# A change to a kernel

A Trainium2 kernel in raw Bass. Each change is traced through the code before it is run; then its result is given, and at the end why.

## The inputs

From the reference program:

~~~python
kernel_name = 'mk_decoder_preln_d2_seqx_r4_b5cb97'
~~~

The reference program's inputs, by name, type and shape:

~~~text
x: float32 [8, 512, 256]
ctx_1024: float32 [8, 64, 256]
L0_attn_Wq: float32 [256, 256]
L0_attn_bq: float32 [256]
L0_attn_Wk: float32 [256, 256]
L0_attn_bk: float32 [256]
L0_attn_Wv: float32 [256, 256]
L0_attn_bv: float32 [256]
L0_attn_Wp: float32 [256, 256]
L0_attn_bp: float32 [256]
L0_xattn_Wq: float32 [256, 256]
L0_xattn_bq: float32 [256]
L0_xattn_Wk: float32 [256, 256]
L0_xattn_bk: float32 [256]
L0_xattn_Wv: float32 [256, 256]
L0_xattn_bv: float32 [256]
L0_xattn_Wo: float32 [256, 256]
L0_xattn_bo: float32 [256]
L0_ffn_w_gate: float32 [1024, 256]
L0_ffn_w_up: float32 [1024, 256]
L0_ffn_w_down: float32 [256, 1024]
L1_attn_w_qkv: float32 [256, 768]
L1_attn_b_qkv: float32 [768]
L1_attn_w_out: float32 [256, 256]
L1_attn_b_out: float32 [256]
L1_xattn_Wq: float32 [256, 256]
L1_xattn_bq: float32 [256]
L1_xattn_Wk: float32 [256, 256]
L1_xattn_bk: float32 [256]
L1_xattn_Wv: float32 [256, 256]
L1_xattn_bv: float32 [256]
L1_xattn_Wo: float32 [256, 256]
L1_xattn_bo: float32 [256]
L1_ffn_sg_w: float32 [512, 256]
L1_ffn_su_w: float32 [512, 256]
L1_ffn_sd_w: float32 [256, 512]
L1_ffn_router_w: float32 [8, 256]
L1_ffn_routing_bias: float32 [8]
L1_ffn_wg: float32 [8, 512, 256]
L1_ffn_wu: float32 [8, 512, 256]
L1_ffn_wd: float32 [8, 256, 512]
~~~

## The kernel

This version passes the check below. Parts that the changes do not touch are left out, as marked.

~~~python
from contextlib import ExitStack
import concourse.bass as bass
from concourse import mybir
F32 = mybir.dt.float32
F16 = mybir.dt.float16
BF16 = mybir.dt.bfloat16
U32 = mybir.dt.uint32
ALU = mybir.AluOpType
ACT = mybir.ActivationFunctionType
AX = mybir.AxisListType
B, T, D = 8, 512, 256
P = 128
NJ = T // P
NC = D // P
# ... lines 15 to 17 left out
BT = NJ * D
LN_EPS = 1e-5
WS = 256.0
# ... lines 21 to 26 left out
NLIN = D * len(LIN)
class Count:
# ... lines 29 to 35 left out
    def done(self):
# ... lines 37 to 39 left out
def tensors(nc, es, r):
    r.X = es.enter_context(nc.sbuf_tensor("X", [P, B * BT], F32))
# ... lines 42 to 44 left out
    r.wh = es.enter_context(nc.sbuf_tensor("wh", [P, NC, NLIN], F16))
    r.wl = es.enter_context(nc.sbuf_tensor("wl", [P, NC, NLIN], F16))
    r.ps = es.enter_context(nc.psum_tensor("ps", [P, 8 * BANK], F32))
def new_semaphore(nc, r, name):
    s = nc.alloc_semaphore(name=name)
    r.semaphores.append(s)
    return s
def end_phase(nc, r):
    nc.clear_and_free_semaphores(r.semaphores)
    r.semaphores = []
    nc.all_engine_barrier()
def banks(r, first, n=1):
    return r.ps[:, first * BANK:(first + n) * BANK]
def setup_phase(nc, r, d):
    with ExitStack() as es:
        stage = es.enter_context(nc.sbuf_tensor("stage", [P, NC, NLIN], F32))
        x_in = new_semaphore(nc, r, ("x_in"))
        w_in = new_semaphore(nc, r, ("w_in"))
        w_hi = new_semaphore(nc, r, ("w_hi"))
        w_lo = new_semaphore(nc, r, ("w_lo"))
        consts = new_semaphore(nc, r, ("consts"))
        block = es.enter_context(nc.Block())
        @block.sync
        def _(sp):
            for c in range(NC):
                sp.dma_start(stage[:, c, :], d["wlin"][c * P:(c + 1) * P, :]).then_inc(w_in, 16)
            for b in range(B):
                sp.dma_start(r.X[:, b * BT:(b + 1) * BT].rearrange("p (j c) -> p j c", c=D),
                             d["x"][b].rearrange("(j p) c -> p j c", p=P)).then_inc(x_in, 16)
            sp.wait_ge(x_in, 16 * B)
        @block.gpsimd
        def _(pool):
            pool.memset(r.ones[:], 1.0).then_inc(consts, 1)
            pool.memset(r.ident[:], 0.0).then_inc(consts, 1)
            pool.memset(r.identb[:], 0.0).then_inc(consts, 1)
            pool.wait_ge(consts, 3)
            for m in (r.ident, r.identb):
                pool.affine_select(out=m[:], in_=m[:], compare_op=ALU.not_equal, fill=1.0, base=0,
                                   pattern=[[-1, P]], channel_multiplier=1).then_inc(consts, 1)
        @block.scalar
        def _(act):
            act.wait_ge(w_in, 16 * NC)
            for c in range(NC):
                act.activation(r.wh[:, c, :], stage[:, c, :], ACT.Copy, scale=WS).then_inc(w_hi, 1)
        @block.vector
        def _(ve):
            for c in range(NC):
                ve.wait_ge(w_hi, c + 1)
                ve.scalar_tensor_tensor(out=r.wl[:, c, :], in0=stage[:, c, :], scalar=WS,
                                        in1=r.wh[:, c, :], op0=ALU.mult, op1=ALU.subtract).then_inc(w_lo, 1)
class Norm:
    def __init__(self, nc, es, tag, r):
        sb = lambda n, s: es.enter_context(nc.sbuf_tensor(f"{tag}_{n}", s, F32))
        sem = lambda n: new_semaphore(nc, r, (f"{tag}_{n}"))
        self.stats, self.mv = sb("stats", [P, NJ, 6]), sb("mv", [P, NJ, 2])
        self.var, self.rstd = sb("var", [P, NJ]), sb("rstd", [P, NJ])
        self.power, self.pad = sb("power", [P, NJ]), sb("pad", [P, 1])
        self.xn = sb("xn", [P, NJ, D])
        self.step, self.var_ready, self.rstd_ready = sem("norm_step"), sem("var_ready"), sem("rstd_ready")
# ... lines 104 to 118 left out
    def apply(self, ve, r, b, used=None):
# ... lines 120 to 126 left out
    def vector(self, ve, r, b, used=None):
# ... lines 128 to 151 left out
        last = nc.tensor.matmul(out, lhs, rhs, start=(n == 0), stop=(n == len(terms) - 1))
# ... lines 153 to 181 left out
def attention_phase(nc, r, d, layer, nb=B):
    binary = layer == 0
    tag = f"at{layer}"
    with ExitStack() as es:
        sb = lambda n, s, t=F32: es.enter_context(nc.sbuf_tensor(f"{tag}_{n}", s, t))
        sem = lambda n: new_semaphore(nc, r, f"{tag}_{n}")
# ... lines 188 to 204 left out
        if binary:
            stage = pexp[:, 0].rearrange("p a (c n) -> p a c n", c=2)[:, :, :, 0:D]
# ... lines 207 to 217 left out
        w_in, consts, mask_zero, w_abs, alpha_done, alpha_ready = (sem(n) for n in ("w_in", "consts", "mask_zero", "w_abs", "alpha_done", "alpha_ready"))
        zeroed, ones_in, step, xt_done, xh_ready, xl_ready = (sem(n) for n in ("zeroed", "ones_in", "step", "xt_done", "xh_ready", "xl_ready"))
# ... lines 220 to 248 left out
        block = es.enter_context(nc.Block())
# ... lines 250 to 370 left out
        def _(act):
# ... lines 372 to 384 left out
            def queries_keys(b, m, first=False):
# ... lines 386 to 388 left out
                scale = alpha[:, m, :] if binary else 1.0 / WS
# ... lines 390 to 415 left out
            def y_high(b, c, started):
# ... lines 417 to 419 left out
                bias, scale = (bv[:, c, :], alpha[:, 4 + c, :]) if binary else (0.0, 1.0)
# ... lines 421 to 449 left out
        def _(ve):
# ... lines 451 to 483 left out
            def max_low(b):
                ve.wait_ge(mh_ready, b + 1)
                ve.scalar_tensor_tensor(out=ml[:], in0=banks(r, MX[0])[0:H, :], scalar=-1.0 / MS, in1=mh[:], op0=ALU.mult, op1=ALU.subtract).then_inc(ml_ready, 1)
            def divide(b, j, started):
# ... lines 488 to 493 left out
                ve.tensor_tensor(y[:, j, :].rearrange("p (h e) -> p h e", e=DH), o[:, :, 0:DH],
                                 rec[:, j, :].unsqueeze(2).broadcast_to([P, H, DH]), ALU.mult).then_inc(y_ready, 1)
            def residual(b, half):
# ... lines 497 to 499 left out
                if binary:
                    ve.tensor_tensor(res.rearrange("p (j n) -> p j n", n=D), banks(r, TAIL).rearrange("p (j n) -> p j n", n=D),
                                     alpha_out[:].unsqueeze(1).broadcast_to([P, 2, D]), ALU.mult).then_inc(out_read, 1)
                    ve.wait_ge(out_read, 4 * b + 2 * half + 1)
                    ve.tensor_tensor(x, x, res, ALU.add).then_inc(out_read, 1)
                    ve.wait_ge(out_read, 4 * b + 2 * half + 2)
                else:
                    ve.scalar_tensor_tensor(out=x, in0=banks(r, TAIL), scalar=1.0 / WS, in1=x, op0=ALU.mult, op1=ALU.add).then_inc(out_read, 1)
                    ve.wait_ge(out_read, 2 * b + half + 1)
                ve.tensor_tensor(xj, xj, bias_out[:].unsqueeze(1).broadcast_to([P, 2, D]), ALU.add)
            def turn(b, p, before, after, after2):
# ... lines 511 to 513 left out
                for k in range(NMAIN):
# ... lines 515 to 518 left out
                    if after2 and k == NORM_AT:
                        norm.apply(ve, r, b + 2, lambda: ve.wait_ge(xt_done, 2 * (b + 2)))
# ... lines 521 to 533 left out
            norm.vector(ve, r, 1, lambda: ve.wait_ge(xt_done, 2))
# ... lines 535 to 545 left out
        def _(pe):
# ... lines 547 to 564 left out
            def transpose_x(b, c, started):
# ... lines 566 to 571 left out
                else:
                    pe.wait_ge(xl_ready, b * 2 + 1)
                for j in range(NJ):
                    last = nc.tensor.transpose(banks(r, TAIL)[:, j * P:(j + 1) * P], norm.xn[:, j, c * P:(c + 1) * P], r.ident[:])
                last.then_inc(xt_done, 1)
            def queries_keys(b, m):
                if m == 0:
                    pe.wait_ge(xl_ready, 2 * (b + 1))
# ... lines 580 to 663 left out
            def turn(b, p, before, after, after2):
                second = isinstance(b, int) and b == 1
# ... lines 666 to 692 left out
            project(1)
            for k in range(NMAX):
                maximum(0, 0, k)
            transpose_max(0)
            turns(pe, turn)
            for j in range(NJ):
                transpose_outputs(nb - 1, j, True)
            for c in range(NC):
# ... lines 701 to 716 stand in the diff
    tr = lambda a: np.ascontiguousarray(np.swapaxes(a, -1, -2))
    a = {"x": f["x"], "ctxT": np.ascontiguousarray(f["ctx_1024"].reshape(B * SKV, D).T)}
    a["w0"] = np.concatenate([tr(f[f"L0_attn_W{n}"]) for n in "qkvp"], axis=1)
    a["wlin"] = np.concatenate([tr(f[f"L0_xattn_W{n}"]) for n in "qkvo"] + [f["L1_attn_w_qkv"], f["L1_attn_w_out"]]
                               + [f[f"L1_xattn_W{n}"] for n in "qkvo"], axis=1)
    for n in "qkvp":
        a[f"a0_b{n}"] = f[f"L0_attn_b{n}"]
    a["a1_bqkv"], a["a1_bout"] = f["L1_attn_b_qkv"], f["L1_attn_b_out"]
    for n in "qkvo":
        a[f"x0_b{n}"], a[f"x1_b{n}"] = f[f"L0_xattn_b{n}"], f[f"L1_xattn_b{n}"]
    a["f_gate"], a["f_up"], a["f_down"] = tr(f["L0_ffn_w_gate"]), tr(f["L0_ffn_w_up"]), tr(f["L0_ffn_w_down"])
    for n, s, w in (("gate", "sg_w", "wg"), ("up", "su_w", "wu"), ("down", "sd_w", "wd")):
# ... lines 729 to 756 stand in the diff
    with ExitStack() as es:
        sb = lambda n, s, t=F32: es.enter_context(nc.sbuf_tensor(f"{tag}_{n}", s, t))
        sem = lambda n: new_semaphore(nc, r, (f"{tag}_{n}"))
        norm = Norm(nc, es, tag, r)
        ctx32, ctxh, ctxl = sb("ctx32", [P, NC, B * SKV]), sb("ctxh", [P, NC, B * SKV], F16), sb("ctxl", [P, NC, B * SKV], F16)
        k32, kh, kl = sb("k32", [P, NC, B * SKV]), sb("kh", [P, NC, B * SKV], F16), sb("kl", [P, NC, B * SKV], F16)
        v_all, vcur = sb("v_all", [SKV, B * D]), sb("vcur", [SKV, D])
        x32, xh, xl = sb("x32", [P, NC, T]), sb("xh", [P, NC, T], F16), sb("xl", [P, NC, T], F16)
        q32, qh, ql = sb("q32", [P, NC, T]), sb("qh", [P, NC, T], F16), sb("ql", [P, NC, T], F16)
        mx, nm, total, rec = sb("mx", [P, NJ]), sb("nm", [P, NJ]), sb("total", [P, NJ]), sb("rec", [P, NJ])
        e, pr, pt = sb("e", [P, NJ, SKV]), sb("pr", [P, NJ, SKV]), sb("pt", [SKV, T])
        z32, zh, zl = sb("z32", [P, NC, T]), sb("zh", [P, NC, T], F16), sb("zl", [P, NC, T], F16)
        bq, bk = sb("bq", [P, NC, 1]), sb("bk", [P, NC, 1])
        bv_row, bias_out = sb("bv_row", [SKV, D]), sb("bias_out", [P, D])
        (w_in, ctxh_ready, ctxl_ready, kps_done, x32_ready, kh_ready, kl_ready, vps_done, v_ready) = (
            sem(n) for n in ("w_in", "ctxh_ready", "ctxl_ready", "kps_done", "x32_ready", "kh_ready", "kl_ready", "vps_done", "v_ready"))
        (xt_done, xh_ready, xl_ready, q_done, q_ready, ql_ready, s_done, nm_ready, e_ready, p_ready, pt_done, pt_ready) = (
            sem(n) for n in ("xt_done", "xh_ready", "xl_ready", "q_done", "q_ready", "ql_ready", "s_done", "nm_ready", "e_ready", "p_ready", "pt_done", "pt_ready"))
        (vcur_ready, att_done, z_ready, zh_ready, zl_ready, out_done, step) = (
            sem(n) for n in ("vcur_ready", "att_done", "z_ready", "zh_ready", "zl_ready", "out_done", "step"))
        flat = lambda t: t[:].rearrange("p c t -> p (c t)")
        block = es.enter_context(nc.Block())
        def three(name, m0, m1, hi, lo):
            at = COL[f"x0{name}"]
            return [(w[:, c, at + m0:at + m1], c, part) for c in range(NC) for w, part in ((r.wh, hi), (r.wh, lo), (r.wl, hi))]
        @block.sync
        def _(sp):
            def const(dst, src):
                sp.dma_start(dst, src, allow_slow_non_contiguous=True).then_inc(w_in, 16)
            const(ctx32[:], d["ctxT"].rearrange("(c p) n -> p c n", p=P))
            const(bq[:], d["x0_bq"].rearrange("(c p) -> p c", p=P).unsqueeze(2))
            const(bk[:], d["x0_bk"].rearrange("(c p) -> p c", p=P).unsqueeze(2))
            const(bv_row[:], d["x0_bv"].partition_broadcast(SKV))
            const(bias_out[:], d["x0_bo"].partition_broadcast(P))
        @block.gpsimd
        def _(pool):
            norm.pool_start(pool)
            def low_q(b):
                pool.wait_ge(q_ready, b + 1)
                pool.tensor_tensor(ql[:], q32[:], qh[:], ALU.subtract).then_inc(ql_ready, 1)
            def turn(b, after):
                if after:
                    norm.pool(pool, b + 1)
                pool.wait_ge(zh_ready, b + 1)
                pool.tensor_tensor(zl[:], z32[:], zh[:], ALU.subtract).then_inc(zl_ready, 1)
                if after:
                    low_q(b + 1)
            norm.pool(pool, 0)
            low_q(0)
            with pool.Fori(0, nb - 1) as b:
                turn(b, True)
            turn(nb - 1, False)
        @block.scalar
        def _(act):
            act.wait_ge(w_in, 16 * 5)
            act.activation(ctxh[:], ctx32[:], ACT.Copy).then_inc(ctxh_ready, 1)
            act.wait_ge(kps_done, 1)
            for m in range(NC):
                act.activation(k32[:, m, :], banks(r, 2 + m), ACT.Identity, bias=bk[:, m, :], scale=1.0 / WS)
                last = act.activation(kh[:, m, :], banks(r, 2 + m), ACT.Identity, bias=bk[:, m, :], scale=1.0 / WS)
            last.then_inc(kh_ready, 1)
            def high_x(b):
                act.wait_ge(xt_done, b + 1)
                act.activation(flat(xh), banks(r, 0, 2), ACT.Copy).then_inc(xh_ready, 1)
            def queries(b):
                act.wait_ge(q_done, b + 1)
                for m in range(NC):
                    act.activation(q32[:, m, :], banks(r, 2 + m), ACT.Identity, bias=bq[:, m, :], scale=1.0 / WS)
                    last = act.activation(qh[:, m, :], banks(r, 2 + m), ACT.Identity, bias=bq[:, m, :], scale=1.0 / WS)
                last.then_inc(q_ready, 1)
            def turn(b, after):
                act.wait_ge(nm_ready, b + 1)
                for j in range(NJ):
                    last = act.activation(e[:, j, :], banks(r, 4)[:, j * SKV:(j + 1) * SKV], ACT.Exp, bias=nm[:, j:j + 1],
                                          scale=scale, accum_out=total[:, j:j + 1])
# ... lines 832 to 835 left out
                act.activation(pt[:], banks(r, 5)[0:SKV, :], ACT.Copy).then_inc(pt_ready, 1)
                act.wait_ge(z_ready, b + 1)
                act.activation(zh[:], z32[:], ACT.Copy).then_inc(zh_ready, 1)
                if after:
                    act.activation(flat(x32), banks(r, 0, 2), ACT.Copy).then_inc(x32_ready, 1)
                    queries(b + 1)
            high_x(0)
            act.wait_ge(xl_ready, 1)
            act.activation(flat(x32), banks(r, 0, 2), ACT.Copy).then_inc(x32_ready, 1)
# ... lines 845 to 849 left out
        def _(ve):
            ve.wait_ge(ctxh_ready, 1)
            ve.tensor_tensor(ctxl[:], ctx32[:], ctxh[:], ALU.subtract).then_inc(ctxl_ready, 1)
            ve.wait_ge(kh_ready, 1)
            ve.tensor_tensor(kl[:], k32[:], kh[:], ALU.subtract).then_inc(kl_ready, 1)
# ... lines 855 to 860 left out
            def low_x(b):
                ve.wait_ge(xh_ready, b + 1)
                ve.tensor_tensor(flat(xl), banks(r, 0, 2), flat(xh), ALU.subtract).then_inc(xl_ready, 1)
            def turn(b, after):
                steps = Count(3)
                ve.tensor_scalar(vcur[:], v_all[:, bass.ds(b * D, D)], 1.0, None, ALU.mult).then_inc(vcur_ready, 1)
# ... lines 867 to 869 left out
                ve.reduce_max(mx[:], banks(r, 4)[:, 0:NJ * SKV].rearrange("p (j s) -> p j s", s=SKV), AX.X).then_inc(step, 1)
                steps.up()
                ve.wait_ge(step, steps.at(b))
                ve.tensor_scalar(nm[:], mx[:], -scale, None, ALU.mult).then_inc(nm_ready, 1)
# ... lines 874 to 879 left out
                ve.tensor_tensor(pr[:], e[:], rec[:].unsqueeze(2).broadcast_to([P, NJ, SKV]), ALU.mult).then_inc(p_ready, 1)
# ... lines 881 to 884 left out
                ve.tensor_tensor(flat(z32), banks(r, 6, 2), flat(x32), ALU.add).then_inc(z_ready, 1)
                ve.wait_ge(out_done, b + 1)
                x = r.X[:, bass.ds(b * BT, BT)]
                ve.scalar_tensor_tensor(out=x, in0=banks(r, 6, 2), scalar=1.0 / WS, in1=x, op0=ALU.mult, op1=ALU.add).then_inc(step, 1)
# ... lines 889 to 899 left out
        def _(pe):
# ... lines 901 to 911 left out
            def transpose_x(b):
                pe.wait_ge(norm.xn_ready, b + 1)
                transpose_tiles(nc, r, norm.xn, 0).then_inc(xt_done, 1)
            def queries(b):
                pe.wait_ge(xl_ready, b + 1)
# ... lines 917 to 955 left out
def quant_ffn_phase(nc, r, d, nb=B):
    tag = "ff"
    FI = 1024
    NI = FI // P
    with ExitStack() as es:
        sb = lambda n, s, t=F32: es.enter_context(nc.sbuf_tensor(f"{tag}_{n}", s, t))
        sem = lambda n: new_semaphore(nc, r, (f"{tag}_{n}"))
        norm = Norm(nc, es, tag, r)
        NW = NC * FI
        stage = sb("stage", [P, 3, NW])
# ... lines 966 to 971 left out
        sg, h, hr, hq, ht = sb("sg", [P, 2, FI]), sb("h", [P, 2, FI]), sb("hr", [P, 2, FI]), sb("hq", [P, 2, FI], BF16), sb("ht", [P, 2, NI, P], BF16)
        hmax, hrec, hscale, hdq = sb("hmax", [P, NJ]), sb("hrec", [P, NJ]), sb("hscale", [P, NJ]), sb("hdq", [P, NJ])
        (w_in, magic_in, abs_ready, tot_done, mean_ready, step, wq_ready, xq_ready, xt_done, xqt_ready) = (
            sem(n) for n in ("w_in", "magic_in", "abs_ready", "tot_done", "mean_ready", "step", "wq_ready", "xq_ready", "xt_done", "xqt_ready"))
        (gate_done, up_done, sg_ready, h_ready, hscale_ready, hr_ready, hq_ready, htps_done, ht_ready, out_done, out_read) = (
            sem(n) for n in ("gate_done", "up_done", "sg_ready", "h_ready", "hscale_ready", "hr_ready", "hq_ready", "htps_done", "ht_ready", "out_done", "out_read"))
        token_step = sem("token_step")
        GATE, UP, DOWN, HT = 1, 3, 5, 7
        block = es.enter_context(nc.Block())
        @block.sync
        def _(sp):
            for n, w in enumerate(("f_gate", "f_up", "f_down")):
                k = NI if n == 2 else NC
                sp.dma_start(stage[:, n, :].rearrange("p (c n) -> p c n", c=k), d[w].rearrange("(c p) n -> p c n", p=P)).then_inc(w_in, 16)
        @block.gpsimd
        def _(pool):
            pool.memset(magic[:], MAGIC).then_inc(magic_in, 1)
            norm.pool_start(pool)
            norm.pool(pool, 0)
            def turn(b, p, before, after):
                for j in range(NJ):
                    if after and j == 1:
                        norm.pool(pool, b + 1)
                    pool.wait_ge(hr_ready, b * NJ + j + 1)
                    pool.tensor_tensor(hq[:, j % 2, :], hr[:, j % 2, :], magic[:].broadcast_to([P, FI]), ALU.subtract).then_inc(hq_ready, 1)
            staggered(pool, nb, turn)
        @block.scalar
        def _(act):
            act.wait_ge(w_in, 48)
            for n in range(3):
                last = act.activation(h[:].rearrange("p a b -> p (a b)"), stage[:, n, :], ACT.Abs, accum_out=rowsum[:, n:n + 1])
                last.then_inc(abs_ready, 1)
                act.wait_ge(abs_ready, n + 1)
            act.wait_ge(magic_in, 1)
            def keep_x(b):
                act.wait_ge(xt_done, b + 1)
                act.activation(xqt[:].rearrange("p c t -> p (c t)"), banks(r, 0).bitcast(BF16), ACT.Copy).then_inc(xqt_ready, 1)
            def squash(b, p, j):
                act.wait_ge(gate_done, b * NJ + j + 1)
                act.activation(sg[:, j % 2, :], banks(r, GATE, 2), ACT.Silu, scale=aq[:, p, 0, j:j + 1]).then_inc(sg_ready, 1)
            def turn(b, p, before, after):
                for j in range(NJ):
                    act.wait_ge(hscale_ready, b * NJ + j + 1)
                    act.activation(hr[:, j % 2, :], h[:, j % 2, :], ACT.Identity, bias=magic[:], scale=hscale[:, j:j + 1]).then_inc(hr_ready, 1)
                    if j < 2:
                        squash(b, p, j + 2)
                    elif after:
                        squash(b + 1, 1 - p, j - 2)
                    act.wait_ge(htps_done, b * NJ + j + 1)
                    act.activation(ht[:, j % 2].rearrange("p i t -> p (i t)"), banks(r, HT).bitcast(BF16), ACT.Copy).then_inc(ht_ready, 1)
                    if after and j == 1:
                        keep_x(b + 1)
            keep_x(0)
            squash(0, 0, 0)
            squash(0, 0, 1)
            staggered(act, nb, turn)
        @block.vector
        def _(ve):
# ... lines 1030 to 1073 left out
            def update(b, j):
                ve.wait_ge(out_done, b * NJ + j + 1)
                x = r.X[:, bass.ds(b * BT + j * D, D)]
                ve.scalar_tensor_tensor(out=x, in0=banks(r, DOWN + j % 2)[:, 0:D], scalar=hdq[:, j:j + 1], in1=x,
                                        op0=ALU.mult, op1=ALU.add).then_inc(out_read, 1)
# ... lines 1079 to 1145 left out
def cross1_phase(nc, r, d, nb=B):
    tag = "x1"
    with ExitStack() as es:
        sb = lambda n, s, t=F32: es.enter_context(nc.sbuf_tensor(f"{tag}_{n}", s, t))
        sem = lambda n: new_semaphore(nc, r, (f"{tag}_{n}"))
# ... lines 1151 to 1166 left out
        (w_in, consts, ctxh_ready, ctxl_ready, kps_done, kh_ready, kl_ready, vps_done, v_ready, ones_in, ksaved, kstacked) = (
            sem(n) for n in ("w_in", "consts", "ctxh_ready", "ctxl_ready", "kps_done", "kh_ready", "kl_ready", "vps_done", "v_ready", "ones_in", "ksaved", "kstacked"))
        (zeroed, xt_done, xh_ready, xl_ready, q_done, q_ready, ql_ready, saved, stacked, cur_ready, mxs_ready, mx_read, mt_done) = (
            sem(n) for n in ("zeroed", "xt_done", "xh_ready", "xl_ready", "q_done", "q_ready", "ql_ready", "saved", "stacked", "cur_ready", "mxs_ready", "mx_read", "mt_done"))
        (mh_ready, ml_ready, rows_in, st_ready, exp_done, av_done, ot_ready, ott_done, y_ready, yt_done, yh_ready, yl_ready, out_done, step) = (
            sem(n) for n in ("mh_ready", "ml_ready", "rows_in", "st_ready", "exp_done", "av_done", "ot_ready", "ott_done", "y_ready", "yt_done", "yh_ready", "yl_ready", "out_done", "step"))
# ... lines 1173 to 1175 left out
        block = es.enter_context(nc.Block())
# ... lines 1177 to 1180 left out
        def _(sp):
# ... lines 1182 to 1195 left out
            for par in range(2):
# ... lines 1197 to 1200 left out
                sp.dma_start(kst[64 * par + 48:64 * par + 50, :, own],
                             krow[:, 0:SKV].unsqueeze(1).broadcast_to([2, NP_ * B, SKV])).then_inc(kstacked, 16)
# ... lines 1203 to 1228 left out
        def _(pool):
            pool.memset(krow[:], MS).then_inc(consts, 1)
            pool.memset(nrow[:], 0.0).then_inc(consts, 1)
            pool.memset(kst[:], 0.0).then_inc(zeroed, 1)
            norm.pool_start(pool)
            def queries(b):
                norm.pool(pool, b)
                pool.wait_ge(q_ready, b + 1)
                pool.tensor_tensor(ql[:], q32[:], qh[:], ALU.subtract).then_inc(ql_ready, 1)
            with pool.Fori(0, nb) as b:
                queries(b)
        @block.scalar
        def _(act):
            act.wait_ge(w_in, 16 * 5)
            act.activation(ctxh[:], ctx32[:], ACT.Copy).then_inc(ctxh_ready, 1)
            act.wait_ge(kps_done, 1)
            for m in range(NC):
                act.activation(k32[:, m, :], banks(r, 2 + m), ACT.Identity, bias=bk[:, m, :], scale=1.0 / WS)
                last = act.activation(kh[:, m, :], banks(r, 2 + m), ACT.Identity, bias=bk[:, m, :], scale=1.0 / WS)
            last.then_inc(kh_ready, 1)
            def high_x(b):
                act.wait_ge(xt_done, b + 1)
                act.activation(flat(xh), banks(r, X_BANK, 2), ACT.Copy).then_inc(xh_ready, 1)
            def queries(b):
                act.wait_ge(q_done, b + 1)
                for m in range(NC):
                    act.activation(q32[:, m, :], banks(r, X_BANK + m), ACT.Identity, bias=bq[:, m, :], scale=1.0 / WS)
                    last = act.activation(qh[:, m, :], banks(r, X_BANK + m), ACT.Identity, bias=bq[:, m, :], scale=1.0 / WS)
                last.then_inc(q_ready, 1)
            def turn(b, p, before, after):
                if after:
                    high_x(b + 1)
                act.wait_ge(mt_done, b + 1)
                act.activation(mh[:], banks(r, AV)[0:H, :], ACT.Copy, scale=-1.0 / MS).then_inc(mh_ready, 1)
                if after:
                    queries(b + 1)
                for k in range(4):
                    act.wait_ge(st_ready, b * 4 + k + 1)
                    act.activation(pexp[:, 2 * k:2 * k + 2, :].rearrange("p i t -> p (i t)"), banks(r, PAIR[k % 2], 2), ACT.Exp, scale=DH ** -0.5).then_inc(exp_done, 1)
                act.wait_ge(yt_done, b + 1)
                act.activation(flat(yh), banks(r, PAIR[1], 2), ACT.Copy).then_inc(yh_ready, 1)
            high_x(0)
            queries(0)
            staggered(act, nb, turn)
        @block.vector
        def _(ve):
# ... lines 1275 to 1278 left out
            ve.memset(vblk[SKV:P, :, :, 32 + DH:32 + DH + 1], 1.0).then_inc(ones_in, 1)
            ve.wait_ge(ctxh_ready, 1)
            ve.tensor_tensor(ctxl[:], ctx32[:], ctxh[:], ALU.subtract).then_inc(ctxl_ready, 1)
            ve.wait_ge(kh_ready, 1)
            ve.tensor_tensor(kl[:], k32[:], kh[:], ALU.subtract).then_inc(kl_ready, 1)
# ... lines 1284 to 1292 left out
            ve.wait_ge(ones_in, 1)
            def low_x(b):
                ve.wait_ge(xh_ready, b + 1)
                ve.tensor_tensor(flat(xl), banks(r, X_BANK, 2), flat(xh), ALU.subtract).then_inc(xl_ready, 1)
            def maximum(b, j):
                ve.wait_ge(mxs_ready, b * NJ + j + 1)
                ve.reduce_max(mx[:, j, :].rearrange("p (par i) -> p i par", par=2), banks(r, PAIR[j % 2], 2).rearrange("p (i par s) -> p i par s", par=2, s=SKV), AX.X).then_inc(mx_read, 1)
            def turn(b, p, before, after):
                steps = Count(NJ + 1)
                ve.tensor_scalar(kcur[:], kst[:].rearrange("p (i b) s -> p i b s", b=B)[:, :, bass.ds(b, 1)].rearrange("p i o s -> p (i o) s"), 1.0, None, ALU.mult)
                ve.tensor_scalar(vcur[:], vblk[:, bass.ds(b, 1)].rearrange("p o i s -> p (o i) s"), 1.0, None, ALU.mult).then_inc(cur_ready, 1)
# ... lines 1304 to 1312 left out
                ve.scalar_tensor_tensor(out=ml[:], in0=banks(r, AV)[0:H, :], scalar=-1.0 / MS, in1=mh[:], op0=ALU.mult, op1=ALU.subtract).then_inc(ml_ready, 1)
# ... lines 1314 to 1318 left out
                for j in range(NJ):
# ... lines 1320 to 1324 left out
                    ve.tensor_tensor(y[:, j, :].rearrange("p (par i e) -> p i par e", par=2, e=DH), o[:, :, :, 0:DH],
                                     rec[:, j, :].rearrange("p (i par) -> p i par", par=2).unsqueeze(3).broadcast_to([P, NP_, 2, DH]), ALU.mult).then_inc(y_ready, 1)
                ve.wait_ge(yh_ready, b + 1)
                ve.tensor_tensor(flat(yl), banks(r, PAIR[1], 2), flat(yh), ALU.subtract).then_inc(yl_ready, 1)
                ve.wait_ge(out_done, b + 1)
                x = r.X[:, bass.ds(b * BT, BT)]
                ve.scalar_tensor_tensor(out=x, in0=banks(r, AV, 2), scalar=1.0 / WS, in1=x, op0=ALU.mult, op1=ALU.add).then_inc(step, 1)
# ... lines 1332 to 1341 left out
        def _(pe):
# ... lines 1343 to 1347 left out
            for s in range(B):
# ... lines 1349 to 1354 left out
            def transpose_x(b):
                pe.wait_ge(norm.xn_ready, b + 1)
                transpose_tiles(nc, r, norm.xn, X_BANK).then_inc(xt_done, 1)
            def queries(b):
                pe.wait_ge(xl_ready, b + 1)
# ... lines 1360 to 1402 left out
                    last.then_inc(ott_done, 1)
                pe.wait_ge(y_ready, NJ * (b + 1))
                transpose_tiles(nc, r, y, PAIR[1]).then_inc(yt_done, 1)
                pe.wait_ge(yl_ready, b + 1)
                for j in range(NJ):
                    last = product(nc, banks(r, AV, 2)[:, j * D:(j + 1) * D], [(part[:, c, j * P:(j + 1) * P], w) for w, c, part in three("o", 0, D, yh, yl)])
                last.then_inc(out_done, 1)
# ... lines 1410 to 1416 stand in the diff
    NW = NC * FI
    with ExitStack() as es0:
# ... lines 1419 to 1436 stand in the diff
            pairs = nb // 2
            assert NE % 2 == 1
            def experts(eng, expert):
                with eng.Fori(0, NE // 2) as k:
                    expert(2 * k, 0, True)
                    expert(2 * k + 1, 1, True)
# ... lines 1443 to 1461 stand in the diff
                        act.wait_ge(gu_done, n + 1)
                        act.activation(sg[:, i % 2, :], banks(r, GU[i % 2][0]), ACT.Silu, scale=1.0 / WS).then_inc(sg_ready, 1)
                        act.wait_ge(h_ready, n + 1)
                        act.activation(hh[:, par, i, :], h[:, par, i, :], ACT.Copy).then_inc(hh_ready, 1)
                        if then is not None and i < 3:
                            then(i)
                def expert(e, q, after):
                    with act.Fori(0, pairs - 1) as k:
                        squash(e, 2 * k + 1, 1)
                        squash(e, 2 * k + 2, 0)
# ... lines 1472 to 1488 stand in the diff
                        ve.wait_ge(sg_ready, n + 1)
                        ve.scalar_tensor_tensor(out=h[:, par, i, :], in0=banks(r, GU[i % 2][1]), scalar=1.0 / WS, in1=sg[:, i % 2, :],
                                                op0=ALU.mult, op1=ALU.mult).then_inc(h_ready, 1)
                        ve.wait_ge(hh_ready, n + 1)
# ... lines 1493 to 1517 stand in the diff
            def _(pe):
                gate, up = (lambda w, q, n=n: w[:, q, n, :].rearrange("p (c n) -> p c n", c=NC) for n in range(2))
                down = lambda w, q: w[:, q, 2, :].rearrange("p (c n) -> p c n", c=NI)
                nc.tensor.matmul(banks(r, 0)[:, 0:1], r.ones[:], r.ones[:, 0:1], start=True, stop=True).then_inc(down_done, 1)
                def gate_up(e, b, q, first=False):
                    for i in range(NI):
                        n = (e * nb + b) * NI + i
                        if i >= 2 or not first:
                            pe.wait_ge(h_ready, n - 1)
                        for w, bank in ((gate, GU[i % 2][0]), (up, GU[i % 2][1])):
                            m = slice(i * P, (i + 1) * P)
                            last = product(nc, banks(r, bank), [(w(part, q)[:, c, m], x[:, c, bass.ds(b * T, T)]) for c in range(NC)
                                                                for part, x in ((wh, xth), (wh, xtl), (wl, xth))])
                        last.then_inc(gu_done, 1)
                def project(e, b, par, q):
                    pe.wait_ge(hl_ready, (e * nb + b + 1) * NI)
                    for j in range(NJ):
                        t = slice(j * P, (j + 1) * P)
                        last = product(nc, banks(r, DN[par], 2)[:, j * D:(j + 1) * D],
                                       [(x[:, par, i, t], down(part, q)[:, i, :]) for i in range(NI) for x, part in ((hh, wh), (hl, wh), (hh, wl))])
                    last.then_inc(down_done, 1)
                def expert(e, q, after):
                    with pe.Fori(0, pairs - 1) as k:
                        gate_up(e, 2 * k + 1, q)
                        project(e, 2 * k, 0, q)
                        gate_up(e, 2 * k + 2, q)
                        project(e, 2 * k + 1, 1, q)
# ... lines 1545 to 1557 stand in the diff
        sb = lambda n, s, t=F32: es.enter_context(nc.sbuf_tensor(f"{tag}_{n}", s, t))
        sem = lambda n: new_semaphore(nc, r, (f"{tag}_{n}"))
        norm = Norm(nc, es, tag, r)
        xh, xl = sb("xh", [P, NC, T], F16), sb("xl", [P, NC, T], F16)
        w32, rwh, rwl = sb("w32", [P, NC, E]), sb("rwh", [P, NC, E], F16), sb("rwl", [P, NC, E], F16)
        bias, iota = sb("bias", [P, E]), sb("iota", [P, E])
        lg, pr = sb("lg", [P, NJ, E]), sb("pr", [P, NJ, E])
# ... lines 1565 to 1578 stand in the diff
                sp.dma_start(xth[:, :, bass.ds(b * T, T)], xh[:]).then_inc(kept, 16)
                sp.dma_start(xtl[:, :, bass.ds(b * T, T)], xl[:]).then_inc(kept, 16)
            sp.wait_ge(kept, 32 * nb + 16)
        @block.gpsimd
        def _(pool):
            for n in range(E):
                last = pool.memset(iota[:, n:n + 1], float(n))
            last.then_inc(iota_in, 1)
            norm.pool_start(pool)
            with pool.Fori(0, nb) as b:
                norm.pool(pool, b)
        @block.scalar
# ... lines 1591 to 1596 stand in the diff
                act.activation(flat(xh), banks(r, 0, 2), ACT.Copy).then_inc(xh_ready, 1)
                act.wait_ge(lg_ready, b + 1)
                act.activation(pr[:], lg[:], ACT.Sigmoid).then_inc(pr_ready, 1)
        @block.vector
        def _(ve):
            ve.wait_ge(rwh_ready, 1)
            ve.scalar_tensor_tensor(out=rwl[:], in0=w32[:], scalar=WS, in1=rwh[:], op0=ALU.mult, op1=ALU.subtract).then_inc(rwl_ready, 1)
            ve.memset(wts[:], 1.0 / WS).then_inc(ones_in, 1)
            ve.wait_ge(kept, 16)
            ve.wait_ge(ones_in, 1)
            ve.wait_ge(iota_in, 1)
            def logits(b):
                ve.wait_ge(xh_ready, b + 1)
                ve.tensor_tensor(flat(xl), banks(r, 0, 2), flat(xh), ALU.subtract).then_inc(xl_ready, 1)
                ve.wait_ge(lg_done, b + 1)
                ve.scalar_tensor_tensor(out=lg[:], in0=banks(r, 2)[:, 0:NJ * E].rearrange("p (j e) -> p j e", e=E), scalar=1.0 / WS,
                                        in1=bias[:].unsqueeze(1).broadcast_to([P, NJ, E]), op0=ALU.mult, op1=ALU.add).then_inc(lg_ready, 1)
            def turn(b, after):
# ... lines 1615 to 1618 left out
                ve.wait_ge(pr_ready, b + 1)
                ve.memset(pad[:], 0.0)
# ... lines 1621 to 1624 left out
                ve.tensor_tensor(total[:], top[:, :, 0:1], top[:, :, 1:2], ALU.add).then_inc(step, 1)
# ... lines 1626 to 1635 left out
                ve.scalar_tensor_tensor(out=share[:], in0=top[:, :, 0:2], scalar=1.0 / WS, in1=rec[:].broadcast_to([P, NJ, 2]),
                                        op0=ALU.mult, op1=ALU.mult).then_inc(step, 1)
                steps.up()
                ve.wait_ge(step, steps.at(b))
                for j in range(NJ):
                    for k in range(2):
                        ve.tensor_scalar(pick[:, k, j, :], iota[:], idxf[:, j, k:k + 1], share[:, j, k:k + 1], ALU.is_equal, ALU.mult).then_inc(step, 1)
                        steps.up()
                ve.wait_ge(step, steps.at(b))
                ve.tensor_tensor(wts[:, bass.ds(b * NJ * NE, NJ * NE)].rearrange("p (j e) -> p j e", e=NE)[:, :, 1:NE],
                                 pick[:, 0], pick[:, 1], ALU.add)
# ... lines 1647 to 1652 stand in the diff
            turn(nb - 1, False)
        @block.tensor
        def _(pe):
            pe.wait_ge(rwl_ready, 1)
            with pe.Fori(0, nb) as b:
                pe.wait_ge(norm.xn_ready, b + 1)
                transpose_tiles(nc, r, norm.xn, 0).then_inc(xt_done, 1)
                pe.wait_ge(xl_ready, b + 1)
                for j in range(NJ):
                    t = slice(j * P, (j + 1) * P)
                    last = product(nc, banks(r, 2)[:, j * E:(j + 1) * E],
                                   [(x[:, c, t], w[:, c, :]) for c in range(NC) for x, w in ((xh, rwh), (xl, rwh), (xh, rwl))])
                last.then_inc(lg_done, 1)
def kernel(**inputs):
# ... lines 1667 to 1676 left out
    out = nc.dram_tensor("out_dram", (B, T, D), F32, kind="ExternalOutput").ap()
    build(nc, d, out)
    r = _run(nc, [arrays], core_ids=[0])
    return r.results[0]["out_dram"]
~~~

## The check

Each version is built for the chip and then run in the instruction-level simulator with its race detector on. The run must end, and the outputs must be finite and agree with the reference within bounds. A version can fail by a data race, a semaphore race, a deadlock, NaN or inf, wrong values, a read of memory that it has not written, or a refusal by the build. The simulator fills memory that was never written with NaN and refuses most reads of bytes that still belong to an earlier tile.

## Change 1, to the kernel above

~~~diff
--- before.py
+++ after.py
@@ -701,16 +701,6 @@
                 transpose_y(nb - 1, c)
             for half in range(2):
                 output(nb - 1, half)
-def store_phase(nc, r, out, nb=B):
-    with ExitStack() as es:
-        stored = new_semaphore(nc, r, ("stored"))
-        block = es.enter_context(nc.Block())
-        @block.sync
-        def _(sp):
-            for b in range(nb):
-                sp.dma_start(out[b].rearrange("(j p) c -> p j c", p=P),
-                             r.X[:, b * BT:(b + 1) * BT].rearrange("p (j c) -> p j c", c=D)).then_inc(stored, 16)
-            sp.wait_ge(stored, 16 * nb)
 def layout(inp):
     import numpy as np
     f = {k: np.asarray(v) for k, v in inp.items()}
@@ -729,28 +719,24 @@
         a[f"m_{n}"] = np.concatenate([tr(f[f"L1_ffn_{s}"])[None], tr(f[f"L1_ffn_{w}"])])
     a["m_router"], a["m_bias"] = tr(f["L1_ffn_router_w"]), f["L1_ffn_routing_bias"]
     return a
-def build(nc, d, out, phases=("at0", "x0", "ff0", "at1", "x1", "moe"), nb=B):
+def build(nc, d, out):
     r = Core()
     r.semaphores = []
     with ExitStack() as es:
         tensors(nc, es, r)
         setup_phase(nc, r, d)
         end_phase(nc, r)
-        for p in phases:
-            if p == "at0":
-                attention_phase(nc, r, d, 0, nb)
-            if p == "at1":
-                attention_phase(nc, r, d, 1, nb)
-            if p == "x0":
-                cross0_phase(nc, r, d, nb)
-            if p == "ff0":
-                quant_ffn_phase(nc, r, d, nb)
-            if p == "x1":
-                cross1_phase(nc, r, d, nb)
-            if p == "moe":
-                experts_phase(nc, r, d, nb)
-            end_phase(nc, r)
-        store_phase(nc, r, out, nb)
+        attention_phase(nc, r, d, 0)
+        end_phase(nc, r)
+        cross0_phase(nc, r, d)
+        end_phase(nc, r)
+        quant_ffn_phase(nc, r, d)
+        end_phase(nc, r)
+        attention_phase(nc, r, d, 1)
+        end_phase(nc, r)
+        cross1_phase(nc, r, d)
+        end_phase(nc, r)
+        experts_phase(nc, r, d, out)
 def cross0_phase(nc, r, d, nb=B):
     tag = "x0"
     scale = float(D) ** -0.5
@@ -1410,7 +1396,7 @@
             transpose_x(0)
             queries(0)
             staggered(pe, nb, turn)
-def experts_phase(nc, r, d, nb=B):
+def experts_phase(nc, r, d, out, nb=B):
     E, FI = 8, 512
     NI = FI // P
     NE = E + 1
@@ -1419,18 +1405,28 @@
         wts = es0.enter_context(nc.sbuf_tensor("mo_wts", [P, B * NJ * NE], F32))
         xth = es0.enter_context(nc.sbuf_tensor("mo_xth", [P, NC, B * T], F16))
         xtl = es0.enter_context(nc.sbuf_tensor("mo_xtl", [P, NC, B * T], F16))
-        route(nc, r, d, nb, wts, xth, xtl, E)
+        stage = es0.enter_context(nc.sbuf_tensor("mo_stage", [P, 3, NW], F32))
+        wh, wl = (es0.enter_context(nc.sbuf_tensor(f"mo_{n}", [P, 2, 3, NW], F16)) for n in ("wh", "wl"))
+        def load_expert(sp, e, done):
+            for n, w in enumerate(("m_gate", "m_up", "m_down")):
+                k = NI if n == 2 else NC
+                sp.dma_start(stage[:, n, :].rearrange("p (c n) -> p c n", c=k),
+                             d[w][bass.ds(e, 1)].rearrange("e (c p) n -> p (e c) n", p=P)).then_inc(done, 16)
+        def high_part(act, q, n):
+            return act.activation(wh[:, q, n, :], stage[:, n, :], ACT.Copy, scale=WS)
+        def low_part(ve, q, n):
+            return ve.scalar_tensor_tensor(out=wl[:, q, n, :], in0=stage[:, n, :], scalar=WS, in1=wh[:, q, n, :],
+                                           op0=ALU.mult, op1=ALU.subtract)
+        route(nc, r, d, nb, wts, xth, xtl, E, load_expert, high_part, low_part)
         end_phase(nc, r)
         with ExitStack() as es:
             tag = "mo"
             sb = lambda n, s, t=F32: es.enter_context(nc.sbuf_tensor(f"{tag}_{n}", s, t))
             sem = lambda n: new_semaphore(nc, r, (f"{tag}_{n}"))
-            stage = sb("stage", [P, 3, NW])
-            wh, wl = sb("wh", [P, 2, 3, NW], F16), sb("wl", [P, 2, 3, NW], F16)
             sg, h = sb("sg", [P, 2, FI]), sb("h", [P, 2, NI, T])
             hh, hl = sb("hh", [P, 2, NI, T], F16), sb("hl", [P, 2, NI, T], F16)
-            (w_in, wh_ready, wl_ready, gu_done, sg_ready, h_ready, hh_ready, hl_ready, down_done) = (
-                sem(n) for n in ("w_in", "wh_ready", "wl_ready", "gu_done", "sg_ready", "h_ready", "hh_ready", "hl_ready", "down_done"))
+            (w_in, wh_ready, wl_ready, gu_done, sg_ready, h_ready, hh_ready, hl_ready, down_done, x_done, stored) = (
+                sem(n) for n in ("w_in", "wh_ready", "wl_ready", "gu_done", "sg_ready", "h_ready", "hh_ready", "hl_ready", "down_done", "x_done", "stored"))
             GU = ((0, 1), (2, 3))
             DN = (4, 6)
             block = es.enter_context(nc.Block())
@@ -1443,19 +1439,21 @@
                 expert(NE - 1, 0, False)
             @block.sync
             def _(sp):
-                with sp.Fori(0, NE) as e:
+                with sp.Fori(0, NE - 1) as e:
                     sp.wait_ge(wl_ready, e * 3 + 1)
-                    for n, w in enumerate(("m_gate", "m_up", "m_down")):
-                        k = NI if n == 2 else NC
-                        sp.dma_start(stage[:, n, :].rearrange("p (c n) -> p c n", c=k),
-                                     d[w][bass.ds(e, 1)].rearrange("e (c p) n -> p (e c) n", p=P)).then_inc(w_in, 16)
+                    load_expert(sp, e + 1, w_in)
+                for b in range(nb):
+                    sp.wait_ge(x_done, b + 1)
+                    sp.dma_start(out[b].rearrange("(j p) c -> p j c", p=P),
+                                 r.X[:, b * BT:(b + 1) * BT].rearrange("p (j c) -> p j c", c=D)).then_inc(stored, 16)
+                sp.wait_ge(stored, 16 * nb)
             @block.scalar
             def _(act):
                 def split(e, q, n):
                     if n == 0:
-                        act.wait_ge(w_in, 48 * (e + 1))
-                        act.wait_ge(down_done, nb * e + 1 - nb if not isinstance(e, int) or e else 1)
-                    act.activation(wh[:, q, n, :], stage[:, n, :], ACT.Copy, scale=WS).then_inc(wh_ready, 1)
+                        act.wait_ge(w_in, 48 * e)
+                        act.wait_ge(down_done, nb * (e - 1) + 1)
+                    high_part(act, q, n).then_inc(wh_ready, 1)
                 def squash(e, b, par, then=None):
                     for i in range(NI):
                         n = (e * nb + b) * NI + i
@@ -1472,17 +1470,14 @@
                     squash(e, nb - 1, 1, (lambda n: split(e + 1, 1 - q, n)) if after else None)
                     if after:
                         squash(e + 1, 0, 0)
-                for n in range(3):
-                    split(0, 0, n)
                 squash(0, 0, 0)
                 experts(act, expert)
             @block.vector
             def _(ve):
                 ve.memset(sg[:, 0, 0:1], 0.0).then_inc(wl_ready, 1)
                 def split(e, q, n):
-                    ve.wait_ge(wh_ready, 3 * e + n + 1)
-                    ve.scalar_tensor_tensor(out=wl[:, q, n, :], in0=stage[:, n, :], scalar=WS, in1=wh[:, q, n, :],
-                                            op0=ALU.mult, op1=ALU.subtract).then_inc(wl_ready, 1)
+                    ve.wait_ge(wh_ready, 3 * (e - 1) + n + 1)
+                    low_part(ve, q, n).then_inc(wl_ready, 1)
                 def hidden(e, b, par, then=None):
                     for i in range(NI):
                         n = (e * nb + b) * NI + i
@@ -1493,25 +1488,25 @@
                         ve.tensor_tensor(hl[:, par, i, :], h[:, par, i, :], hh[:, par, i, :], ALU.subtract).then_inc(hl_ready, 1)
                         if then is not None and i < 3:
                             then(i)
-                def update(e, b, par):
+                def update(e, b, par, final):
                     ve.wait_ge(down_done, e * nb + b + 2)
                     for j in range(NJ):
                         x = r.X[:, bass.ds(b * BT + j * D, D)]
-                        ve.scalar_tensor_tensor(out=x, in0=banks(r, DN[par], 2)[:, j * D:(j + 1) * D],
-                                                scalar=wts[:, bass.ds(b * NJ * NE + j * NE + e, 1)], in1=x, op0=ALU.mult, op1=ALU.add)
+                        last = ve.scalar_tensor_tensor(out=x, in0=banks(r, DN[par], 2)[:, j * D:(j + 1) * D],
+                                                       scalar=wts[:, bass.ds(b * NJ * NE + j * NE + e, 1)], in1=x, op0=ALU.mult, op1=ALU.add)
+                    if final:
+                        last.then_inc(x_done, 1)
                 def expert(e, q, after):
                     with ve.Fori(0, pairs - 1) as k:
                         hidden(e, 2 * k + 1, 1)
-                        update(e, 2 * k, 0)
+                        update(e, 2 * k, 0, not after)
                         hidden(e, 2 * k + 2, 0)
-                        update(e, 2 * k + 1, 1)
+                        update(e, 2 * k + 1, 1, not after)
                     hidden(e, nb - 1, 1, (lambda n: split(e + 1, 1 - q, n)) if after else None)
-                    update(e, nb - 2, 0)
+                    update(e, nb - 2, 0, not after)
                     if after:
                         hidden(e + 1, 0, 0)
-                    update(e, nb - 1, 1)
-                for n in range(3):
-                    split(0, 0, n)
+                    update(e, nb - 1, 1, not after)
                 hidden(0, 0, 0)
                 experts(ve, expert)
             @block.tensor
@@ -1545,13 +1540,12 @@
                     gate_up(e, nb - 1, q)
                     project(e, nb - 2, 0, q)
                     if after:
-                        pe.wait_ge(wl_ready, 3 * (e + 2) + 1)
+                        pe.wait_ge(wl_ready, 3 * (e + 1) + 1)
                         gate_up(e + 1, 0, 1 - q)
                     project(e, nb - 1, 1, q)
-                pe.wait_ge(wl_ready, 4)
                 gate_up(0, 0, 0, True)
                 experts(pe, expert)
-def route(nc, r, d, nb, wts, xth, xtl, E):
+def route(nc, r, d, nb, wts, xth, xtl, E, load_expert, high_part, low_part):
     tag = "ro"
     NE = E + 1
     with ExitStack() as es:
@@ -1565,14 +1559,15 @@
         top, idx, idxf = sb("top", [P, NJ, E]), sb("idx", [P, NJ, E], U32), sb("idxf", [P, NJ, E])
         total, rec, share = sb("total", [P, NJ, 1]), sb("rec", [P, NJ, 1]), sb("share", [P, NJ, 2])
         pick, pad = sb("pick", [P, 2, NJ, E]), sb("hold", [P, 1])
-        (w_in, iota_in, rwh_ready, rwl_ready, ones_in, xt_done, xh_ready, xl_ready, lg_done, lg_ready, pr_ready, kept, step) = (
-            sem(n) for n in ("w_in", "iota_in", "rwh_ready", "rwl_ready", "ones_in", "xt_done", "xh_ready", "xl_ready", "lg_done", "lg_ready", "pr_ready", "kept", "step"))
+        (w_in, expert_in, wh_ready, iota_in, rwh_ready, rwl_ready, ones_in, xt_done, xh_ready, xl_ready, lg_done, lg_ready, pr_ready, kept, step) = (
+            sem(n) for n in ("w_in", "expert_in", "wh_ready", "iota_in", "rwh_ready", "rwl_ready", "ones_in", "xt_done", "xh_ready", "xl_ready", "lg_done", "lg_ready", "pr_ready", "kept", "step"))
         flat = lambda t: t[:].rearrange("p c t -> p (c t)")
         block = es.enter_context(nc.Block())
         @block.sync
         def _(sp):
             sp.dma_start(w32[:], d["m_router"].rearrange("(c p) n -> p c n", p=P)).then_inc(w_in, 16)
             sp.dma_start(bias[:], d["m_bias"].partition_broadcast(P)).then_inc(kept, 16)
+            load_expert(sp, 0, expert_in)
             with sp.Fori(0, nb) as b:
                 sp.wait_ge(xh_ready, b + 1)
                 sp.wait_ge(xl_ready, b + 1)
@@ -1591,6 +1586,9 @@
         def _(act):
             act.wait_ge(w_in, 16)
             act.activation(rwh[:], w32[:], ACT.Copy, scale=WS).then_inc(rwh_ready, 1)
+            act.wait_ge(expert_in, 48)
+            for n in range(3):
+                high_part(act, 0, n).then_inc(wh_ready, 1)
             with act.Fori(0, nb) as b:
                 act.wait_ge(xt_done, b + 1)
                 act.wait_ge(kept, 32 * b + 16)
@@ -1647,6 +1645,9 @@
                 steps.done()
             norm.vector(ve, r, 0)
             logits(0)
+            ve.wait_ge(wh_ready, 3)
+            for n in range(3):
+                low_part(ve, 0, n)
             with ve.Fori(0, nb - 1) as b:
                 turn(b, True)
                 logits(b + 1)
~~~

### Trace

1. Hunks in order.
- 701: `store_phase` goes.
- 729: `build` is unrolled and `out` passes to `experts_phase`; the six phases keep their order.
- 1410/1419: `stage`, `wh`, `wl` move into `es0`; helpers `load_expert`, `high_part`, `low_part` appear; semaphores `x_done`, `stored` are added.
- 1443: SP loads experts 1..8 and stores `out`; act's `split` is renumbered.
- 1472: act loses its three splits of expert 0; VE's `split` is renumbered.
- 1493: `update` gains `final`; VE loses its splits of expert 0.
- 1545: PE loses `pe.wait_ge(wl_ready, 4)`; its later wait becomes `3 * (e + 1) + 1`.
- 1565, 1591, 1647: `route` loads and splits expert 0, with `expert_in` and `wh_ready`.

2. Space. NW = 2·512 = 1024. `stage` takes 12288 bytes, `wh` and `wl` 12288 each, so 36864 bytes now also live during `route`. Beside them stand X 32768, the linear weights 2·12288, `wts` 1152 and `xth`/`xtl` 2·16384, about 128 KiB in all. Route's visible tiles are small (`xn` 4 KiB, `xh` and `xl` 2 KiB each). That is well below the 208 KiB usable that the Trainium skill's SBUF page gives.

3. Does expert 0 arrive properly in `route`? SP issues three DMAs on `expert_in`, total 48. Act waits 48, writes wh slot 0 three times and raises `wh_ready` to 3. VE does `ve.wait_ge(wh_ready, 3)`, then three `low_part`s, which read `stage` (ordered through act) and `wh`. The full count 48 is what the DMA page demands. Slot 0 of `wl` has no reader in `route`. Operands: a plain ACTIVATE copy to F16, and a VE operation on SBUF inputs of 128 partitions. Both are legal, and both have the shape of the old code.

4. Can the new waits in `route` close a cycle? VE's `logits(0)` needs `xh_ready` 1, which act raises in its loop after the high parts. Those need only SP's DMAs, issued before SP's own loop. VE's wait for `wh_ready` comes after that. No instruction waits on VE's low parts, so nothing is circular.

5. Crossing to the experts block: `end_phase` runs `nc.all_engine_barrier()` after the route block. PE's reads of wh/wl slot 0, and SP's overwrite of `stage` with expert 1, are placed behind that barrier. `wts` crosses the same boundary with no increment of its own.

6. SP trips. `wl_ready` starts with `ve.memset(sg[:, 0, 0:1], 0.0).then_inc(wl_ready, 1)`, giving 1. At e=0, wait 1, load expert 1. At e=1, wait 4: VE's splits of expert 1 give 1+3 = 4, so `stage` is free; load expert 2. At e=7, wait 22 = 1+21, load expert 8. The leading dimension is 1+8 = 9, so index 8 is in bounds.

7. Act and VE splits, called for experts 1..8. Expert 1: `w_in` 48, `down_done` ≥ 1 (the dummy matmul). Expert 2: 96 and nb+1 = 9, which says all eight projects of expert 0 have finished with slot 0. Expert 8: 384 and 57. VE waits 3(e-1)+n+1: 1, 2, 3 for expert 1 and 22, 23, 24 for expert 8. Act's total is 24. PE after expert e waits 3(e+1)+1: 4 at e=0 and 25 at e=7, against VE's total of 1+24 = 25. The counts agree.

8. Store. `final` is `not after`, true only for expert 8. VE updates b = 0,1 (k=0), 2,3, 4,5, then 6 and 7; `x_done` climbs 1..8 in the order of b. SP waits b+1, stores that slice, then waits `stored` 128. The increment sits on the last of four VE writes; the skill describes VE's queue as strict FIFO, so the earlier three precede it. No later writer of X exists.

9. The removed wait, `pe.wait_ge(wl_ready, 4)`: what else hung on it? It ordered PE after expert 0's wl, now done by the barrier. But `wl_ready` was also the signal of VE's memset of `sg[:, 0, 0:1]`. The old chain was memset → `wl_ready` ≥ 4 → PE `gate_up(0, 0, 0, True)` → `gu_done` → act's write of `sg`.

10. Follow the new start of the experts block. PE issues the dummy matmul and then `gate_up(0, 0, 0, True)`. For i=0 and 1 the test `if i >= 2 or not first` skips the `h_ready` wait, so PE has no wait of any kind before `last.then_inc(gu_done, 1)`. Act begins with `squash(0, 0, 0)`: i=0, n=0, `act.wait_ge(gu_done, 1)`, then `act.activation(sg[:, i % 2, :], ...)`, writing `sg[:, 0, :]`, column 0 included. VE's first instruction is the memset of that same column.

11. Does any other edge order the two writes? The memset's increment is awaited by SP at 1 and by PE at 4 only after most of expert 0. SP's resulting load reaches act through `w_in` 48, in `split(1, 1, 0)`, first called within the last squash of expert 0. Act's first write of `sg` comes long before. The barrier lies before the memset, which sits inside the block. VE's own order does not order act's write. So two engines write the same four bytes per partition with nothing between them.

12. Would values suffer? The memset is one short instruction, while act waits for a group of PE products, so in time the memset most likely lands first and the Silu result survives. The fault is one of ordering, and a late memset would zero a column of gate values.

13. Other consequences of the lost wait: PE's dummy matmul writes bank 0 and then `gate_up` writes bank 0 with `start`, on one engine in program order. `h`, `hh`, `hl` keep their semaphores. The DN banks keep their `hl_ready` chain after `update`. Nothing further opens on these buffers.

14. Weighing: counts, space, store and preloading all hold. The fault found is the write-write pair on `sg[:, 0, 0:1]` between VE's memset and act's first Silu, unordered on every schedule. A race detector that follows semaphore order should report it at the start of the expert block; only a detector judging by actual overlap in time would let it through. The forecast is a data race.

Verdict before the run: it fails with a data race (chance of passing: 22 in 100).

### Result

The version failed with a data race.

~~~text
RaceCondition: Single-core race (core 0)
WRITE(mo_sg) without proper synchronization with prior op WRITE(mo_sg) which is DVE instruction #2621, but this WRITE is only synchronized with DVE instructions through #2620.
Prior Instruction I-16721 : DVE Memset out=[dt.float32@mo_sg_set:[[1024, 128], [1, 1]]] mode=Const constant=0  update:S[mo_wl_ready]++1
Current Instruction I-16336 : ACT Activation wait:S[mo_gu_done]>=1 out=[dt.float32@mo_sg_set:[[1024, 128], [1, 512]]] in=[dt.float32@ps_set:[[4096, 128], [1, 512]], 0, 0.00390625, 0] func=ActivationFunctionType.Silu  update:S[mo_sg_ready]++1
~~~

## Trying a fix

Steps 9 to 11 found it: DVE instruction #2621 is the memset of `sg[:, 0, 0:1]` raising `mo_wl_ready`, and the ACT Silu waits only for `mo_gu_done` ≥ 1. Act needs the edge PE used to carry: a wait on `wl_ready` before its first `squash`.

~~~diff
--- before.py
+++ after.py
@@ -1471,4 +1471,5 @@
                     if after:
                         squash(e + 1, 0, 0)
+                act.wait_ge(wl_ready, 1)
                 squash(0, 0, 0)
                 experts(act, expert)
~~~

The wait puts the memset before every write of `sg` by act. It cannot block, since the memset is VE's first instruction and waits for nothing. Increments 2 to 4 of `wl_ready` need `wh_ready`, which act raises after this wait, so no uncounted increment races it, and no total changes. What remains is a second fault that the first hid, in the later loads or the store; the trace's counts there, recounted, agree. Chance of passing: 90 in 100.

The patched version passed the check.

The run confirms that the wait orders act's first Silu after the memset and that nothing else the check sees remains (not run on a chip). It cures the fault and keeps the whole change; act merely waits for a memset that itself waits for nothing. "the edge PE used to carry" is incomplete: SP's load and act's `w_in` wait carried one too. A `wl_ready` wait of 1 before PE's `gate_up(0, 0, 0, True)` would also restore an edge; no run tested it.

## Why change 1 failed

The deciding rule comes from the message and the Trainium skill's overview page: engines run independently and only semaphores order them. In the kernel before, two chains led from the memset to act's first Silu: PE's removed wait before its products, and SP's `wl_ready` wait, its load, and act's `w_in` wait in the removed split of expert 0.

Harm on a chip is unclear: the memset has no wait while the Silu waits for PE products, so it likely lands first (not run), but nothing guarantees it.

The trace in hindsight. The forecast was right, and for the real cause. Steps 9 to 11 decided it.

Step 5 says `wts` has "no increment of its own"; its memset raises `ones_in`, and only the later sum of `pick` has none. Step 9's "The old chain was" is incomplete: a second chain ran through SP and `w_in`.

Step 8 draws completed writes from "strict FIFO". The patched version keeps those lines; the simulator accepted them, a chip was not run.

Step 7 puts PE's wait "after expert e"; it stands inside expert e, before the last `project`. The counts hold.

Step 2 needs the width of the linear weights, whose list `LIN` is left out; the twelve blocks of `wlin` in `layout` give the same 12288 bytes. Its listed sizes sum to 128128 bytes, about 125 KiB. The pass bears out that the space suffices and that no semaphore wait is left unmet.

To carry over. When a wait is removed because its data now arrives earlier, list every access that the wait also ordered, including a dummy memset that only seeds the count, and check that each later conflicting access is still ordered after it, as by a chain of semaphores or a barrier.
